# A change to a kernel

A Trainium2 kernel in Tile for eight cores. Each change is traced through the code before it is run; then its result is given, and at the end why.

## The inputs

From the reference program:

~~~python
kernel_name = 'mk_audio_tower_d1_tok_audfeat512_r4_913191'
~~~

The reference program's inputs, by name, type and shape, before any split over the cores:

~~~text
x: bfloat16 [16, 32, 750]
L0_tok_W_ve: bfloat16 [128, 32]
L0_tok_b_ve: bfloat16 [128]
L0_tok_W_lin: bfloat16 [128, 128]
L0_tok_b_lin: bfloat16 [128]
L0_attn_wq: bfloat16 [128, 128]
L0_attn_bq: bfloat16 [128]
L0_attn_wk: bfloat16 [128, 128]
L0_attn_bk: bfloat16 [128]
L0_attn_wv: bfloat16 [128, 128]
L0_attn_bv: bfloat16 [128]
L0_attn_wg: bfloat16 [128, 128]
L0_attn_bg: bfloat16 [128]
L0_ffn_Wr: bfloat16 [128, 8]
L0_ffn_W1: bfloat16 [8, 128, 512]
L0_ffn_b1: bfloat16 [8, 512]
L0_ffn_W2: bfloat16 [8, 512, 128]
L0_ffn_b2: bfloat16 [8, 128]
~~~

## The kernel

This version passes the check below.

~~~python
import numpy as np
import ml_dtypes
import concourse.bass as bass
from concourse import mybir
from concourse.libnrt import PhysicalAddress, logical_to_physical_core_id
from concourse.kernels.custom_comms.operand import get_peer_info
from concourse.kernels.custom_comms.mesh import tile_mesh_allgather_device, tile_mesh_alltoall_device
F32 = mybir.dt.float32
BF = mybir.dt.bfloat16
A = mybir.ActivationFunctionType
OP = mybir.AluOpType
X = mybir.AxisListType.X
GROUPS = [list(range(8))]
NB, T, E, H = 2, 750, 128, 8
C = 125
NCH = 6
NT = 12
CAP = 1024
SLOT = 64
def input_shard_spec():
    return {"x": (("core_a", "core_b", "hbm"), None, None)}
LIM = 11.5
GRID = [0.4, 1.1, 1.25, 1.35, 1.45, 1.6, 2.2]
COARSE, FINE = 1, 4
def _search_consts():
    e = np.array([-LIM] + GRID + [LIM])
    w = np.diff(e)
    steps = [(j + 1) * 8.0 ** -(k + 1) for k in range(COARSE + FINE) for j in range(7)]
    row = np.concatenate([GRID, w[:7], [-LIM], w[1:] - w[:-1], [w[0]], [CAP - 0.5] * 4, [2 * CAP - 1 - 8 * NT * C] * 3, [CAP - 0.5] * 7, steps])
    return np.tile(row, (128, 1)).astype(np.float32)
def _consts():
    gam = 1.0 - 2.0 ** (-5.0 - np.arange(H, dtype=np.float64))
    t = np.arange(T)
    hd = np.repeat(np.arange(H), 16)
    ga = gam[hd]
    qt = 0.25 * ga[:, None] ** (-t[None, :].astype(np.float64))
    vt = np.zeros((128, NCH, 128))
    for n in range(NCH):
        vt[:C, n] = 0.5 * ga[None, :] ** (n * C + np.arange(C)[:, None])
    eye = np.eye(128)
    u = np.full(128, 128.0 ** -0.5)
    w = u - eye[127]
    rot = eye - 2.0 * np.outer(w, w) / (w @ w)
    rot0 = rot.copy()
    rot0[127] = 0.0
    def split(m):
        hi = m.astype(ml_dtypes.bfloat16).astype(np.float64)
        return hi, m - hi
    r0h, r0l = split(rot0.T)
    rh, rl = split(rot)
    mask = np.zeros((128, C))
    mask[:C] = (np.arange(C)[:, None] >= np.arange(C)[None, :])
    incl = (np.arange(128)[:, None] <= np.arange(C)[None, :])
    iota = np.tile(np.repeat(np.arange(1, SLOT + 1), 2), (128, 1))
    bm = (hd[:, None] == hd[None, :]).astype(np.float64)
    eo = np.stack([hd % 2 == 0, hd % 2 == 1], axis=1)
    a = np.concatenate([eye, r0h, r0l, np.full((128, 128), 1.0 / 128), rh, rl, eo], axis=1)
    par = np.stack([np.arange(128) % 2 == 0, np.arange(128) % 2 == 1], axis=1)
    b = np.concatenate([mask, incl, np.ones((128, 128)), iota, bm, par], axis=1)
    bf = ml_dtypes.bfloat16
    return a.astype(bf), b.astype(bf), qt.astype(np.float32), vt.reshape(128, -1).astype(np.float32)
def kernel(tc, ins, outs):
    nc = tc.nc
    out = outs[0]
    v, s, p, g = nc.vector, nc.scalar, nc.tensor, nc.gpsimd
    ca_np, cb_np, qtab_np, vtab_np = _consts()
    d_ca = nc.inline_tensor(ca_np, name="c_a")
    d_cb = nc.inline_tensor(cb_np, name="c_b")
    sc_np = _search_consts()
    d_sc = nc.inline_tensor(sc_np, name="c_sc")
    d_qt = nc.inline_tensor(qtab_np, name="c_qt")
    d_vt = nc.inline_tensor(vtab_np, name="c_vt")
    d_one = nc.inline_tensor(np.ones((1, NB * T), ml_dtypes.bfloat16), name="c_one")
    d_zero = nc.inline_tensor(np.zeros((128, 384), ml_dtypes.bfloat16), name="c_zero")
    nosync = mybir.DependencyInfo(mybir.DependencyClass.NoSync, mybir.DependencyReason.DATA)
    def after(ins, prev, why):
        tc.add_manual_dep(ins.ins, prev.ins.name, nosync, reason=why)
    with tc.sbuf_pool(name="cst", bufs=1) as cp, tc.sbuf_pool(name="wk", bufs=2) as wp:
        def ct(shape, dt, name):
            return cp.tile(shape, dt, name=name)
        xs = ct([64, T], BF, "xs")
        nc.sync.dma_start(out=xs[:], in_=ins["x"].rearrange("b c t -> (b c) t"))
        ca = ct([128, ca_np.shape[1]], BF, "ca")
        nc.scalar.dma_start(out=ca[:], in_=d_ca[:, :])
        wn = ct([128, 5, 128], BF, "wn")
        names = ["L0_tok_W_lin", "L0_attn_wq", "L0_attn_wk", "L0_attn_wv", "L0_attn_wg"]
        nc.sync.dma_start(out=wn[:, 0, :], in_=ins[names[0]][:, :])
        wvez = ct([128, 2, 65], BF, "wvez")
        blz = ct([128, 65], BF, "blz")
        v.memset(wvez[:], 0.0)
        v.memset(blz[:], 0.0)
        for b in range(2):
            nc.sync.dma_start(out=wvez[:, b, 32 * b:32 * b + 32], in_=ins["L0_tok_W_ve"][:, :])
        bve = ct([128, 1], BF, "bve")
        nc.sync.dma_start(out=bve[:], in_=ins["L0_tok_b_ve"].rearrange("(p o) -> p o", o=1))
        wr = ct([128, 8], BF, "wr")
        nc.gpsimd.dma_start(out=wr[:], in_=ins["L0_ffn_Wr"][:, :])
        nc.gpsimd.dma_start(out=blz[:, 64:65], in_=ins["L0_tok_b_lin"].rearrange("(p o) -> p o", o=1))
        for i in range(1, 5):
            nc.sync.dma_start(out=wn[:, i, :], in_=ins[names[i]][:, :])
        wT = ct([128, 4, 128], BF, "wT")
        for i, k in enumerate(["L0_attn_bq", "L0_attn_bk", "L0_attn_bv", "L0_attn_bg"]):
            nc.gpsimd.dma_start(out=wT[127:128, i, :], in_=ins[k].rearrange("(o p) -> o p", o=1))
        xn = ct([128, 2, T], BF, "xn")
        nc.gpsimd.dma_start(out=xn[127:128].rearrange("p b t -> p (b t)"), in_=d_one[:, :])
        cb = ct([128, cb_np.shape[1]], BF, "cb")
        nc.scalar.dma_start(out=cb[:], in_=d_cb[:, :])
        qtab = ct([128, T], F32, "qtab")
        nc.scalar.dma_start(out=qtab[:], in_=d_qt[:, :])
        vtab = ct([128, NCH, 128], F32, "vtab")
        nc.sync.dma_start(out=vtab[:].rearrange("p a t -> p (a t)"), in_=d_vt[:, :])
        rows = ct([40, 128], BF, "rows")
        nc.gpsimd.dma_start(out=rows[0:32], in_=ins["L0_ffn_b1"].rearrange("e (k p) -> (e k) p", p=128))
        nc.gpsimd.dma_start(out=rows[32:40], in_=ins["L0_ffn_b2"][:, :])
        sc = ct([128, sc_np.shape[1]], F32, "sc")
        nc.gpsimd.dma_start(out=sc[:], in_=d_sc[:, :])
        w1 = ct([128, 8, 512], BF, "w1")
        w2 = ct([128, 8, 4, 128], BF, "w2")
        nc.sync.dma_start(out=w1[:], in_=ins["L0_ffn_W1"].rearrange("e d f -> d e f"))
        for e in range(0, 8, 4):
            nc.sync.dma_start(out=w2[:, e:e + 4].rearrange("p e k d -> p (e k) d"),
                              in_=ins["L0_ffn_W2"][e:e + 4].rearrange("e (k p) d -> p (e k) d", p=128))
        every = ct([128, 8, 4, 384], BF, "every")
        nc.sync.dma_start(out=every[:].rearrange("p r g d -> p (r g) d"), in_=d_zero[:, :].unsqueeze(1).to_broadcast([128, 32, 384]))
        every2 = nc.dram_tensor("every2", [128, 8, 4, 384], BF)
        identb = ca[:, 0:128]
        rot0h = ca[:, 128:256]
        rot0l = ca[:, 256:384]
        onesm = ca[:, 384:512]
        roth = ca[:, 512:640]
        rotl = ca[:, 640:768]
        eob = ca[:, 768:770]
        tri = cb[:, 0:C]
        incl = cb[:, C:2 * C]
        o = 2 * C
        oneb2 = cb[:, o:o + 128]
        oneb = cb[:, o:o + C]
        iota = cb[:, o + 128:o + 256]
        bmb = cb[:, o + 256:o + 384]
        parb = cb[:, o + 384:o + 386]
        eps = ct([128, 1], F32, "eps")
        tiny = ct([128, 1], F32, "tiny")
        dum = ct([128, 1], F32, "dum")
        sm = ct([64, T], F32, "sm")
        shl = ct([128, T], BF, "shl")
        smb = ct([65, T], BF, "smb")
        d = ct([64, T], F32, "d")
        nine = ct([64, T], F32, "nine")
        v.memset(eps[:], 1e-5)
        s.activation(dum[:], eps[:], A.Abs_reciprocal_sqrt)
        v.memset(d[:, 0:1], 0.0)
        v.memset(nine[:], 0.9)
        v.memset(smb[64:65, :], 20.0)
        g.memset(tiny[:], 1e-30)
        ini = ct([64, 1], F32, "ini")
        sf = ct([64, T], F32, "sf")
        sb = ct([64, T], F32, "sb")
        v.tensor_tensor(d[:, 1:T], xs[:, 1:T], xs[:, 0:T - 1], OP.subtract)
        v.tensor_scalar(ini[:], d[:, T - 1:T], 10.0, None, OP.mult)
        v.tensor_tensor_scan(sf[:], nine[:], d[:], 0.0, OP.mult, OP.add)
        scan_b = v.tensor_tensor_scan(sb[:, 375:][:, ::-1], nine[:, 375:], d[:, 375:][:, ::-1], ini[:], OP.mult, OP.add)
        v.tensor_tensor(smb[0:64, 375:], sf[:, 375:], sb[:, 375:], OP.add)
        v.tensor_tensor_scan(sb[:, :375][:, ::-1], nine[:, :375], d[:, :375][:, ::-1], sb[:, 375:376], OP.mult, OP.add)
        v.tensor_tensor(smb[0:64, :375], sf[:, :375], sb[:, :375], OP.add)
        wlth = ct([128, 256], BF, "wlth")
        wltl = ct([128, 128], BF, "wltl")
        w2f = ct([65, 2, 128], F32, "w2f")
        w2h = ct([128, 2, 128], BF, "w2h")
        w2l = ct([65, 2, 128], BF, "w2l")
        w2n = ct([65, 2, 128], BF, "w2n")
        wnT = ct([128, 512], BF, "wnT")
        wrc = ct([128, 8], F32, "wrc")
        wr9 = ct([128, 2, 9], BF, "wr9")
        wsq = ct([128, 8], F32, "wsq")
        wnrm = ct([128, 8], F32, "wnrm")
        wrs = ct([128, 8], F32, "wrs")
        onesf = ct([128, 128], F32, "onesf")
        identf = ct([128, 128], F32, "identf")
        eof = ct([128, 2], F32, "eof")
        b1f = ct([128, 8, 4], F32, "b1f")
        b2f = ct([128, 8], F32, "b2f")
        for b in range(2):
            s.copy(wvez[:, b, 64:65], bve[:])
        v.memset(onesf[:], 1.0)
        g.memset(wr9[:], 1.0 / 128)
        g.memset(wr9[:, 1, 8:9], 0.0)
        with tc.psum_pool(name="pw", bufs=1, reuse_waits="tile") as pp:
            pl = pp.tile([128, 256], F32, name="pl")
            pt = pp.tile([128, 4, 128], BF, name="pt")
            p2s = [pp.tile([65, 256], F32, name=f"p2{b}") for b in range(2)]
            pr = pp.tile([128, 16], F32, name="pr")
            p.matmul(pr[:, 0:8], lhsT=onesm, rhs=wr[:], start=True, stop=True, skip_group_check=True)
            v.tensor_tensor(wrc[:], wr[:], pr[:, 0:8], OP.subtract)
            g.tensor_copy(wr9[:, 0, 0:8], wrc[:])
            g.tensor_tensor(wr9[:, 1, 0:8], wrc[:], wr9[:, 0, 0:8], OP.subtract)
            v.tensor_tensor(wsq[:], wrc[:], wrc[:], OP.mult)
            p.matmul(pr[:, 8:16], lhsT=onesf[:], rhs=wsq[:], start=True, stop=True, skip_group_check=True)
            s.activation(wrs[:], pr[:, 8:16], A.Abs_reciprocal_sqrt, bias=tiny[:])
            v.tensor_tensor(wnrm[:], pr[:, 8:16], wrs[:], OP.mult)
            p.matmul(pl[:, 0:128], lhsT=wn[:, 0, :], rhs=identb, start=True, stop=True, skip_group_check=True)
            p.matmul(pl[:, 128:256], lhsT=wn[:, 0, :], rhs=rot0h, start=True, stop=False, skip_group_check=True)
            p.matmul(pl[:, 128:256], lhsT=wn[:, 0, :], rhs=rot0l, start=False, stop=True, skip_group_check=True)
            s.copy(wlth[:], pl[:])
            after(scan_b, v.tensor_tensor(wltl[:], pl[:, 128:256], wlth[:, 128:256], OP.subtract), "weights first")
            for b in range(2):
                p2 = p2s[b]
                p.matmul(p2[:, 0:256], lhsT=blz[:], rhs=ca[:, 0:256], start=True, stop=False, skip_group_check=True)
                p.matmul(p2[:, 128:256], lhsT=blz[:], rhs=rot0l, start=False, stop=False, skip_group_check=True)
                p.matmul(p2[:], lhsT=wvez[:, b, :], rhs=wlth[:], start=False, stop=False, skip_group_check=True)
                p.matmul(p2[:, 128:256], lhsT=wvez[:, b, :], rhs=wltl[:], start=False, stop=True, skip_group_check=True)
                s.mul(w2n[:, b, :], p2[:, 128:256], 0.05)
                s.mul(w2f[:, b, :], p2[:, 0:128], 0.05)
            for i in range(4):
                p.transpose(pt[:, i, :], wn[:, 1 + i, :], identb)
            s.copy(wnT[:].rearrange("p (i e) -> p i e", i=4), pt[:])
        qT = ct([128, 2, T], BF, "qT")
        kT = ct([128, 2, 2, T], BF, "kT")
        gt = ct([128, 2, T], F32, "gt")
        h1T = ct([128, 2, T], F32, "h1T")
        kk = ct([128, NCH, 2, 128], BF, "kk")
        vp = ct([128, NCH, 2, 8, 32], BF, "vp")
        h2T = ct([128, NT, C], BF, "h2T")
        S0 = ct([128, 2, 128], BF, "S0")
        g.memset(vp[:, 3:].rearrange("p n b h d -> p (n b h d)").bitcast(F32), 0.0)
        g.memset(S0[:], 0.0)
        g.tensor_copy(eof[:], eob)
        g.tensor_copy(identf[:], identb)
        g.memset(vp[:, :3].rearrange("p n b h d -> p (n b h d)").bitcast(F32), 0.0)
        for sl in (slice(375, T), slice(0, 375)):
            g.tensor_tensor(sm[:, sl], sf[:, sl], sb[:, sl], OP.add)
            g.tensor_copy(shl[0:64, sl], smb[0:64, sl])
            g.tensor_tensor(shl[64:128, sl], sm[:, sl], smb[0:64, sl], OP.subtract)
            if sl.start:
                g.tensor_copy(w2h[0:64], w2f[0:64])
                g.tensor_copy(w2h[64:128], w2f[0:64])
                g.tensor_tensor(w2l[0:64], w2f[0:64], w2h[0:64], OP.subtract)
                g.tensor_copy(w2l[64:65], w2f[64:65])
        with tc.psum_pool(name="pret", bufs=1, reuse_waits="tile") as pp:
            def bank(tag):
                return pp.tile([128, 512], F32, name=tag, bufs=2 if tag == "x" else 1)
            last = {}
            def chain(key, ins):
                if key in last:
                    after(ins, last[key], "bank order")
                last[key] = ins
            sqs, phs = {}, {}
            def norm_a(hf, b, tag):
                sl = slice(375 * hf, 375 * hf + 375)
                ph = phs[hf, b] = bank(tag)
                p.matmul(ph[:, 0:375], lhsT=w2n[:, b, :], rhs=smb[:, sl], start=True, stop=True)
                sq = sqs[hf, b] = wp.tile([128, 375], BF, name="sq")
                s.activation(sq[:], ph[:, 0:375], A.Square)
            def norm_b(hf, b, tag):
                sl = slice(375 * hf, 375 * hf + 375)
                pv = bank(tag)
                p.matmul(pv[:, 0:375], lhsT=onesm, rhs=sqs[hf, b][:], start=True, stop=True)
                rs = wp.tile([128, 375], F32, name="rs")
                last["rs"] = s.activation(rs[:], pv[:, 0:375], A.Abs_reciprocal_sqrt, bias=eps[:])
                v.tensor_tensor(xn[0:127, b, sl], phs[hf, b][0:127, 0:375], rs[0:127], OP.mult)
            def query(hf, b, tag="x"):
                sl = slice(375 * hf, 375 * hf + 375)
                def mm():
                    ps = bank(tag)
                    p.matmul(ps[:, 0:375], lhsT=wT[:, 0, :], rhs=xn[:, b, sl], start=True, stop=True)
                    return ps
                def ev(ps):
                    v.tensor_tensor(qT[:, b, sl], ps[:, 0:375], qtab[:, sl], OP.mult)
                return mm, ev
            def key(hf, b, tag="x"):
                sl = slice(375 * hf, 375 * hf + 375)
                def mm():
                    ps = bank(tag)
                    p.matmul(ps[:, 0:375], lhsT=wT[:, 1, :], rhs=xn[:, b, sl], start=True, stop=True)
                    return ps
                def ev(ps):
                    s.activation(kT[:, 0, b, sl], ps[:, 0:375], A.Copy, scale=eof[:, 0:1])
                    v.tensor_scalar(kT[:, 1, b, sl], ps[:, 0:375], eof[:, 1:2], None, OP.mult)
                return mm, ev
            def key_value(n, tag="x"):
                def mm():
                    pkv = bank(tag)[:].rearrange("p (b d) -> p b d", b=2)
                    for b in range(2):
                        p.matmul(pkv[:C, b], lhsT=xn[:, b, n * C:(n + 1) * C], rhs=wT[:, 1:3, :].rearrange("p a t -> p (a t)"), start=True, stop=True)
                    return pkv
                def ev(pkv):
                    if n > 0:
                        s.copy(kk[:C, n], pkv[:C, :, 0:128])
                    for e in range(2):
                        v.tensor_tensor(vp[:C, n, :, e::2, 16 * e:16 * e + 16],
                                        pkv[:C, :, 128:256].rearrange("p b (c e d) -> p e b c d", e=2, d=16)[:, e],
                                        vtab[:C, n:n + 1, :].rearrange("p o (c e d) -> p e o c d", e=2, d=16)[:, e].to_broadcast([C, 2, 4, 16]), OP.mult)
                return mm, ev
            def gate(hf, b, tag="x"):
                sl = slice(375 * hf, 375 * hf + 375)
                def mm():
                    pg = bank(tag)
                    p.matmul(pg[:, 0:375], lhsT=wT[:, 3, :], rhs=xn[:, b, sl], start=True, stop=True)
                    return pg
                def ev(pg):
                    th = wp.tile([128, 375], F32, name="th")
                    s.activation(th[:], pg[:, 0:375], A.Tanh, scale=0.5)
                    v.scalar_tensor_tensor(gt[:, b, sl], th[:], 1.0, pg[:, 0:375], OP.add, OP.mult)
                return mm, ev
            def residual(hf, b, tag="x"):
                sl = slice(375 * hf, 375 * hf + 375)
                def mm():
                    ps = bank(tag)
                    p.matmul(ps[:, 0:375], lhsT=w2h[:, b, :], rhs=shl[:, sl], start=True, stop=False)
                    p.matmul(ps[:, 0:375], lhsT=w2l[:, b, :], rhs=smb[:, sl], start=False, stop=True)
                    return ps
                def ev(ps):
                    s.copy(h1T[:, b, sl], ps[:, 0:375])
                return mm, ev
            def expert_biases():
                def mm():
                    pb = bank("x")[:].bitcast(BF)[:, 0:40]
                    p.transpose(pb, rows[:], identb[:40, :40])
                    return pb
                def ev(pb):
                    v.tensor_copy(b1f[:].rearrange("p e k -> p (e k)"), pb[:, 0:32])
                    v.tensor_copy(b2f[:], pb[:, 32:40])
                return mm, ev
            state = {6: S0}
            pss, sts, pos_, h2fs, rts = {}, {}, {}, {}, {}
            def scores(n):
                cs = slice(n * C, (n + 1) * C)
                pss[n] = [bank(f"ps{gi}")[:, 0:4 * C].rearrange("p (b e c) -> p b e c", b=2, e=2) for gi in range(4)]
                for b in range(2):
                    for eo in range(2):
                        for gi in range(4):
                            r = slice(32 * gi, 32 * gi + 32)
                            p.matmul(pss[n][gi][:C, b, eo], lhsT=kT[r, eo, b, cs], rhs=qT[r, b, cs], start=True, stop=True)
                sts[n] = [wp.tile([128, 2, 2, C], BF, name=f"sT{gi}") for gi in range(4)]
            def causal(n, gi):
                sT = sts[n][gi]
                sv, pv_ = sT[:C].rearrange("p a b c -> p (a b) c"), pss[n][gi][:C].rearrange("p a b c -> p (a b) c")
                if gi < 1:
                    v.tensor_tensor(sv, pv_, tri[:C].unsqueeze(1).to_broadcast([C, 4, C]), OP.mult)
                else:
                    s.copy(sv, pv_)
                    g.affine_select(sv, sv, pattern=[[0, 4], [-1, C]], compare_op=OP.is_ge, fill=0.0, base=0, channel_multiplier=1)
            def from_state(n, S):
                cs = slice(n * C, (n + 1) * C)
                po = pos_[n] = bank("po")[:, 0:2 * C].rearrange("p (b c) -> p b c", b=2)
                for b in range(2):
                    chain(("po", n), p.matmul(po[:, b], lhsT=S[:, b, :], rhs=qT[:, b, cs], start=(b == 0), stop=False, skip_group_check=True))
            def add_state(n):
                for b in range(2):
                    chain("kvplg", p.matmul(kvp[:, b, :], lhsT=kk[:C, n, b, :],
                                            rhs=vp[:C, n, b].rearrange("p (c e) d -> p c (e d)", e=2).rearrange("p c (a d) -> p c a d", d=16)[:, :, 0:4:3],
                                            start=(n == NCH - 1 and b == 0), stop=(n == 1), skip_group_check=True))
                S = wp.tile([128, 2, 128], BF, name="S")
                v.tensor_tensor(S[:], kvp, bmb.unsqueeze(1).to_broadcast([128, 2, 128]), OP.mult)
                return S
            def values(n):
                for b in range(2):
                    for eo in range(2):
                        for c in range(4):
                            chain(("po", n), p.matmul(pos_[n][32 * c:32 * c + 32, b], lhsT=vp[:C, n, b, 2 * c + eo, :], rhs=sts[n][c][:C, b, eo, :],
                                                      start=False, stop=(eo == 1), skip_group_check=True))
            def gated(n):
                cs = slice(n * C, (n + 1) * C)
                u = wp.tile([128, 2, C], F32, name="u")
                h2fs[n] = wp.tile([128, 2, C], F32, name="h2f")
                v.tensor_tensor(u[:], pos_[n], gt[:, :, cs], OP.mult)
                v.tensor_tensor(h2fs[n][:], u[:], h1T[:, :, cs], OP.add)
            def parts(n):
                h2f = h2fs[n]
                lo_ = wp.tile([128, 2, C], BF, name="lo_")
                sqh = wp.tile([128, 2, C], BF, name="sqh")
                hi = h2T[:].rearrange("p (b n) c -> p n b c", b=2)[:, n]
                s.copy(hi, h2f[:])
                s.activation(sqh[:], h2f[:], A.Square)
                g.tensor_tensor(lo_[:], h2f[:], hi, OP.subtract)
                rts[n] = (hi, lo_, sqh)
            def router(n):
                hi, lo_, sqh = rts[n]
                for b in range(2):
                    t = b * NCH + n
                    mm = [(hi[:, b], wr9[:, 0], 0, 9), (hi[:, b], wr9[:, 1], 0, 9), (lo_[:, b], wr9[:, 0], 0, 9), (sqh[:, b], onesm[:, 0:1], 9, 10)]
                    for q, (l, r, a0, a1) in enumerate(mm):
                        chain("kvplg", p.matmul(plg[:C, t, a0:a1], lhsT=l, rhs=r, start=False, stop=(q in (2, 3)), skip_group_check=True))
            def issue(units):
                return [(ev, mm()) for mm, ev in units]
            def drain(pending):
                for ev, ps in pending:
                    ev(ps)
            ET = mybir.EngineType
            with tc.manual_schedule(engines={ET.PE, ET.DVE, ET.Activation, ET.Pool}):
                norm_a(1, 0, "ps0")
                norm_a(1, 1, "ps2")
                norm_b(1, 0, "ps1")
                norm_b(1, 1, "ps3")
                pw = bank("po")
                p.matmul(pw[:], lhsT=roth, rhs=wnT[:], start=True, stop=False)
                p.matmul(pw[:], lhsT=rotl, rhs=wnT[:], start=False, stop=True)
                s.copy(wT[0:127].rearrange("p i e -> p (i e)"), pw[0:127])
                norm_a(0, 0, "x")
                norm_a(0, 1, "x")
                drain(issue([query(1, 0, "ps0"), key(1, 0, "ps1"), query(1, 1, "ps2"), key(1, 1, "ps3")]))
                norm_b(0, 0, "po")
                norm_b(0, 1, "kvplg")
                s.activation(dum[:], eps[:], A.Tanh)
                kvplg = bank("kvplg")
                kvp = kvplg[:, 0:256].rearrange("p (b d) -> p b d", b=2)
                plg = kvplg[:, 256:256 + 10 * NT].rearrange("p (t k) -> p t k", k=10)
                drain(issue([key_value(5), gate(1, 0, "ps0"), gate(1, 1, "ps1"), query(0, 0, "ps2"), key(0, 0, "ps3"), query(0, 1), key(0, 1, "po")]))
                late = issue([residual(1, 0), residual(1, 1), gate(0, 0, "po")])
                scores(5)
                drain(late)
                late = issue([gate(0, 1), residual(0, 0), residual(0, 1, "po")])
                for n in range(5, -1, -1):
                    for gi in range(4):
                        causal(n, gi)
                    if n == 5:
                        drain(late)
                    if n == 0:
                        s.activation(dum[:], eps[:], A.Abs_reciprocal_sqrt)
                    one = issue([key_value(n - 1)] if n > 0 else []) + issue([expert_biases()] if n == 2 else [])
                    if n < 5:
                        gated(n + 1)
                    if n > 0:
                        scores(n - 1)
                    if n < 4:
                        router(n + 2)
                    if n > 0:
                        state[n] = add_state(n)
                    drain(one)
                    if n < 5:
                        parts(n + 1)
                    from_state(n, state[n + 1])
                    values(n)
                gated(0)
                router(1)
                parts(0)
                router(0)
            lg = ct([128, 8, NT + 1], F32, "lg")
            lgl = lg[:C, :, 0:NT]
            mean = ct([128, NT], F32, "mean")
            var = ct([128, NT], F32, "var")
            rs2 = ct([128, NT], F32, "rs2")
            nmr = ct([128, NT], F32, "nmr")
            plt = plg.rearrange("p t k -> p k t")
            g.memset(lg[:], -1e30)
            g.tensor_copy(lg[:, :, NT:NT + 1], wnrm[:].unsqueeze(2))
            v.tensor_copy(mean[:C], plt[:C, 8])
            v.tensor_tensor(var[:C], mean[:C], mean[:C], OP.mult)
            v.tensor_tensor(var[:C], plt[:C, 9], var[:C], OP.subtract)
            s.activation(rs2[:C], var[:C], A.Abs_reciprocal_sqrt, bias=eps[:C])
            v.tensor_tensor(lgl, plt[:C, 0:8], rs2[:C].unsqueeze(1).to_broadcast([C, 8, NT]), OP.mult)
            v.scalar_tensor_tensor(nmr[:C], mean[:C], -1.0, rs2[:C], OP.mult, OP.mult)
        le = ct([128, 8, NT + 1], F32, "le")
        tile_mesh_alltoall_device(tc, le[:], lg[:], replica_groups=GROUPS)
        E_ = ct([128, NT, 8, 4], BF, "E_")
        rl = ct([128, 8, NT], F32, "rl")
        ev = E_[:C].rearrange("p t e q -> p q e t")
        g.tensor_copy(ev[:, 1], lgl)
        g.tensor_tensor(rl[:C], lgl, ev[:, 1], OP.subtract)
        g.tensor_copy(ev[:, 2], rl[:C])
        g.tensor_tensor(ev[:, 3], rl[:C], ev[:, 2], OP.subtract)
        lev = le[:C, :, 0:NT]
        nrm = le[:, 0, NT:NT + 1]
        lo = ct([128, 1], F32, "lo")
        wid = ct([128, 1], F32, "wid")
        th = ct([128, 7], F32, "th")
        nth = ct([128, 7], F32, "nth")
        nlo = ct([128, 1], F32, "nlo")
        cnt = ct([128, 7], BF, "cnt")
        pas = ct([128, 8], F32, "pas")
        pas2 = ct([128, 8], F32, "pas2")
        num = ct([128, 1], F32, "num")
        gs = ct([128, 16], F32, "gs")
        jst = ct([128, COARSE + FINE, 7], F32, "jst")
        res = ct([128, 2, 4], F32, "res")
        allr = ct([128, 2, 8, 4], F32, "allr")
        v.memset(res[:], 0.0)
        v.memset(pas[:], 1.0)
        cvec = sc[:, 23:30]
        P = ct([128, NT, 4, SLOT, 2], BF, "P")
        PT = ct([128, 4, NT, C], BF, "PT")
        XT = ct([128, 8, 4, SLOT], BF, "XT")
        YT = ct([128, 4, 4, SLOT, 2], BF, "YT")
        Y = ct([128, 4, 4, 128], BF, "Y")
        ob = ct([128, 4, 384], BF, "ob")
        v.memset(ob[:], 0.0)
        wt = ct([128, 8, NT], F32, "wt")
        mkb = ct([128, 8, 4, 3], BF, "mkb")
        cmb = ct([128, 8, 4, 3], BF, "cmb")
        posm = ct([128, NT, 8], F32, "posm")
        sE = ct([128, 4, 4, 2, 4], F32, "sE")
        lw = ct([128, 4, 8], F32, "lw")
        wv = ct([128, 4, 8], F32, "wv")
        cm = ct([128, 4, 8], F32, "cm")
        ws = ct([128, 4, 4], F32, "ws")
        posb = ct([128, NT, 8], BF, "posb")
        cmx = ct([128, 1], F32, "cmx")
        cmi = ct([128, 1], mybir.dt.int32, "cmi")
        with tc.psum_pool(name="pf", bufs=1) as pp, tc.sbuf_pool(name="hp", bufs=2) as hp:
            pq = pp.tile([128, 512], F32, name="pq")
            xf = ct([128, NT, 128], BF, "xf")
            def normalized():
                for t0 in range(0, NT, 4):
                    pxt = pp.tile([128, 512], F32, name="pg", bufs=3)[:].bitcast(BF).rearrange("p (g d) -> p g d", d=128)
                    for t in range(t0, t0 + 4):
                        p.transpose(pxt[:C, t - t0, :], h2T[:, t, :], identb)
                        if t % 2:
                            s.activation(xf[:C, t, :], pxt[:C, t - t0, :], A.Identity, scale=rs2[:C, t:t + 1], bias=nmr[:C, t:t + 1])
                        else:
                            v.tensor_scalar(xf[:C, t, :], pxt[:C, t - t0, :], mean[:C, t:t + 1], rs2[:C, t:t + 1], OP.subtract, OP.mult)
            def count(k, plan):
                for jj, c in enumerate(plan):
                  scr = hp.tile([128, 8, NT], BF, name="scr" + c)
                  with nc.allow_low_precision(reason="integers up to 96 are exact in bfloat16"):
                    if c == "s":
                        s.activation(scr[:C], lev, A.Sign, bias=nth[:C, jj:jj + 1], accum_out=cnt[:C, jj:jj + 1])
                    else:
                        (v if c == "v" else g).tensor_scalar(scr[:C], lev, th[:C, jj:jj + 1], None, OP.is_ge, OP.add, accum_out=cnt[:C, jj:jj + 1])
                pc = pq[:, 8 * (k % 2):8 * (k % 2) + 7]
                p.matmul(pc, lhsT=oneb2[:C], rhs=cnt[:C], start=True, stop=True, skip_group_check=True)
                return pc
            def uniform(k, plan):
                first = v.tensor_scalar(th[:], jst[:, k], lo[:], None, OP.add)
                if "s" in plan:
                    v.tensor_scalar(nth[:, 4:7], th[:, 4:7], -1.0, None, OP.mult)
                pc = count(k, plan)
                v.scalar_tensor_tensor(pas2[:, 0:7], pc, 1.0, sc[:, 23:30] if "s" in plan else sc[:, 30:37], OP.mult, OP.is_ge, accum_out=num[:])
                return first, v.scalar_tensor_tensor(lo[:], num[:], jst[:, k, 0:1], lo[:], OP.mult, OP.add)
            v.tensor_scalar(th[:], sc[:, 0:7], nrm, None, OP.mult)
            v.tensor_scalar(gs[:], sc[:, 7:23], nrm, None, OP.mult)
            v.tensor_scalar(nth[:], th[:], -1.0, None, OP.mult)
            pc = count(1, "vvvvsss")
            mx1 = ct([128, 1], F32, "mx1")
            m2 = ct([1, 1], F32, "m2")
            nm = ct([128, 1], F32, "nm")
            ex = ct([128, 8, NT], F32, "ex")
            es = ct([128, 1], F32, "es")
            v.tensor_reduce(mx1[:C], lev, mybir.AxisListType.XY, OP.max)
            p.transpose(pq[0:1, 256:256 + C], mx1[:C, :], identf[:C, :C])
            v.tensor_tensor(pas[:, 0:7], pc, cvec, OP.is_ge)
            v.scalar_tensor_tensor(pas2[:], pas[:], 1.0, gs[:, 8:16], OP.mult, OP.mult, accum_out=wid[:])
            v.scalar_tensor_tensor(pas2[:], pas[:], 1.0, gs[:, 0:8], OP.mult, OP.mult, accum_out=lo[:])
            v.tensor_scalar(jst[:].rearrange("p k j -> p (k j)"), sc[:, 37:], wid[:], None, OP.mult)
            for k in range(COARSE):
                uniform(k, "vvvvsss")
            v.tensor_reduce(m2[:], pq[0:1, 256:256 + C], X, OP.max)
            p.matmul(pq[:, 400:401], lhsT=onesf[0:1, :], rhs=m2[:], start=True, stop=True, skip_group_check=True)
            v.tensor_copy(res[:, 0, 1:2], pq[:, 400:401])
            v.tensor_scalar(nm[:], res[:, 0, 1:2], -1.0, None, OP.mult)
            s.activation(ex[:C], lev, A.Exp, bias=nm[:C], accum_out=es[:C])
            p.matmul(pq[:, 402:403], lhsT=onesf[:C, :], rhs=es[:C], start=True, stop=True, skip_group_check=True)
            v.reciprocal(res[:, 0, 2:3], pq[:, 402:403])
            v.tensor_copy(res[:, 0, 0:1], lo[:])
            tile_mesh_allgather_device(tc, allr[:, 0], res[:, 0], "R p f -> S p R f", replica_groups=GROUPS)
            early = uniform(COARSE, "vvvvsss")[1]
            v.tensor_tensor(wt[:C], lgl, allr[:C, 0, :, 1:2].to_broadcast([C, 8, NT]), OP.subtract)
            ex_ins = s.activation(wt[:C], wt[:C], A.Exp)
            v.tensor_tensor(ev[:, 0], wt[:C], allr[:C, 0, :, 2:3].to_broadcast([C, 8, NT]), OP.mult)
            normalized()
            v.memset(cmb[:C, :, :, 0:1], 0.0)
            mkv = mkb[:C].rearrange("p e g i -> p e (g i)")
            after(s.activation(dum[:], eps[:], A.Gelu), ex_ins, "one table switch")
            mk_ins = v.tensor_tensor(mkv, lgl, allr[:C, 0, :, 0:1].to_broadcast([C, 8, NT]), OP.is_ge)
            after(mk_ins, early, "a round in the exchange's shadow")
            v.tensor_copy(cmb[:C, :, :, 1:2], mkb[:C, :, :, 0:1])
            v.tensor_tensor(cmb[:C, :, :, 2:3], mkb[:C, :, :, 0:1], mkb[:C, :, :, 1:2], OP.add)
            def positions(ps):
                p.matmul(ps[:C], lhsT=incl[:C], rhs=mkb[:C].rearrange("p e g i -> p (e g i)"), start=True, stop=False, skip_group_check=True)
                p.matmul(ps[:C], lhsT=oneb[:C], rhs=cmb[:C].rearrange("p e g i -> p (e g i)"), start=False, stop=True, skip_group_check=True)
                return ps[:C].rearrange("p (e t) -> p e t", e=8)
            v.tensor_tensor(posb[:C].rearrange("p t e -> p e t"), positions(pq[:, 128:224]), mkv, OP.mult)
            pcn = pq[0:1, 224:256].rearrange("p (e g) -> p e g", e=8)
            p.matmul(pcn, lhsT=oneb[:C, 0:1], rhs=cmb[:C, :, :, 2], start=True, stop=False, skip_group_check=True)
            p.matmul(pcn, lhsT=oneb[:C, 0:1], rhs=mkb[:C, :, :, 2], start=False, stop=True, skip_group_check=True)
            v.tensor_reduce(res[0:1, 1, 1:2], pcn, mybir.AxisListType.XY, OP.max)
            def pairs(x, t):
                return x[:C, t, :].rearrange("p (j o e) -> p j o e", o=1, e=2).to_broadcast([C, 4, SLOT, 2])
            def gather(pp):
                for gr in range(4):
                    pg = pp.tile([128, 512], F32, name="pg", bufs=3)
                    for i in range(3):
                        t = gr * 3 + i
                        last["P"] = v.tensor_tensor(P[:C, t], iota[:C].rearrange("p (o c e) -> p o c e", o=1, e=2).to_broadcast([C, 4, SLOT, 2]),
                                        pairs(posb, t), OP.is_equal)
                        p.matmul(pg[:], lhsT=xf[:C, t, :], rhs=P[:C, t].rearrange("p j c e -> p (j c e)"), start=(i == 0), stop=(i == 2))
                    s.copy(XT[:, :, gr, :].rearrange("p (j e) c -> p j e c", e=2), pg[:].rearrange("p (j c e) -> p j e c", j=4, e=2))
            def rounds(first, pp, hp):
                pE = pp.tile([128, 512], F32, name="pg", bufs=3)[:, 0:384].rearrange("p (i g j k) -> p i g j k", i=3, g=4, j=4)
                def spread(t):
                    ppt = pp.tile([128, 512], F32, name="pg", bufs=3)[:].bitcast(BF).rearrange("p (g d) -> p g d", d=128)
                    for j in range(4):
                        p.transpose(ppt[:, j, :C], P[:C, t, j].rearrange("p c e -> p (c e)"), identb[:C, :C])
                    v.tensor_copy(PT[:, :, t, :], ppt[:, 0:4, :C])
                    for j in range(4):
                        p.matmul(pE[:, t % 3, t // 3, j, :], lhsT=P[:C, t, j].rearrange("p c e -> p (c e)"),
                                 rhs=E_[:C, t, 2 * j:2 * j + 2, :].rearrange("p e q -> p (e q)"), start=True, stop=True, skip_group_check=True)
                def slot_data():
                    v.tensor_reduce(sE[:].rearrange("p g j e q -> p (g j e q)"), pE.rearrange("p i g j k -> p (g j k) i"), X, OP.add)
                    sv = sE[:].rearrange("p g j e q -> p q g (j e)")
                    g.tensor_tensor(lw[:], sv[:, 1], sv[:, 2], OP.add)
                    g.tensor_tensor(lw[:], lw[:], sv[:, 3], OP.add)
                    g.tensor_tensor(wv[:].rearrange("p g (j e) -> p (g j) e", e=2), sE[:, :, :, :, 0].rearrange("p g j e -> p (g j) e"),
                                    parb.unsqueeze(1).to_broadcast([128, 16, 2]), OP.mult)
                def weights():
                    v.tensor_tensor(cm[:], lw[:], allr[:, 1, :, 0:1].rearrange("p e o -> p o e").to_broadcast([128, 4, 8]), OP.is_ge)
                    v.tensor_tensor(cm[:], cm[:], wv[:], OP.mult)
                    cv = cm[:].rearrange("p g (j e) -> p e g j", e=2)
                    last["ws"] = v.tensor_tensor(ws[:], cv[:, 0], cv[:, 1], OP.add)
                def expert(e):
                    hh = hp.tile([128, 4, 256], BF, name="hh")
                    xe = XT[:, e].rearrange("p g c -> p (g c)")
                    for k in range(4):
                        if k % 2 == 0:
                            pu = pp.tile([128, 2, 256], F32, name="pu", bufs=2)
                        p.matmul(pu[:, k % 2], lhsT=w1[:, e, k * 128:(k + 1) * 128], rhs=xe, start=True, stop=True)
                        s.activation(hh[:, k, :], pu[:, k % 2], A.Gelu, bias=b1f[:, e, k:k + 1])
                    py = pp.tile([128, 256], F32, name="py")
                    for k in range(4):
                        p.matmul(py[:], lhsT=w2[:, e, k, :], rhs=hh[:, k, :], start=(k == 0), stop=(k == 3))
                    j = e // 2
                    yt = v.tensor_scalar(YT[:, j, :, :, e % 2], py[:].rearrange("p (g c) -> p g c", g=4), b2f[:, e:e + 1], None, OP.add)
                    if first and e >= 4:
                        after(yt, last["ws"], "weights before the last experts")
                def scaled(j):
                    if j % 2 == 0:
                        last["pyt"] = pp.tile([128, 512], F32, name="pyt")
                    pyt = last["pyt"][:].bitcast(BF).rearrange("p (j g d) -> p j g d", j=2, d=128)[:, j % 2]
                    for gr in range(4):
                        p.transpose(pyt[:, gr, :], YT[:, j, gr].rearrange("p c e -> p (c e)"), identb)
                    v.tensor_tensor(Y[:, :, j, :], pyt[:, 0:4], ws[:, :, j:j + 1].to_broadcast([128, 4, 128]), OP.mult)
                def combine(acc, j):
                    for gr in range(4):
                        for jj in range(3):
                            chain(("acc", gr), p.matmul(acc[gr][:C, 128 * jj:128 * jj + 128], lhsT=PT[:, j, 3 * gr:3 * gr + 3, :].rearrange("p t c -> p (t c)")[:, jj::3],
                                                        rhs=Y[:, gr, j, :], start=(j == 0 and jj == 0 and not first), stop=(j == 3), skip_group_check=True))
                for e in range(4):
                    expert(e)
                    for t in range(3 * e, 3 * e + 3):
                        spread(t)
                slot_data()
                weights()
                scaled(0)
                scaled(1)
                expert(4)
                expert(5)
                scaled(2)
                expert(6)
                expert(7)
                scaled(3)
                acc = [pp.tile([128, 512], F32, name="pq" if gr == 3 else "pg", bufs=1 if gr == 3 else 3) for gr in range(4)]
                if first:
                    for gr in range(4):
                        for jj in range(3):
                            chain(("acc", gr), p.matmul(acc[gr][:C, 128 * jj:128 * jj + 128], lhsT=h2T[:, 3 * gr:3 * gr + 3, :].rearrange("p t c -> p (t c)")[:, jj::3],
                                                        rhs=identb, start=(jj == 0), stop=False, skip_group_check=True))
                for j in range(4):
                    combine(acc, j)
                for gr in range(4):
                    if first:
                        (s.copy if gr % 2 else v.tensor_copy)(ob[:C, gr, :], acc[gr][:C, 0:384])
                    else:
                        v.tensor_tensor(ob[:C, gr, :], ob[:C, gr, :], acc[gr][:C, 0:384], OP.add)
            gather(pp)
            for k in range(COARSE + 1, COARSE + FINE):
                head, _ = uniform(k, "vvvvsss" if k < COARSE + 2 else "vvvvvvv")
                after(head, last["P"], "dispatch first")
            v.tensor_copy(res[:, 1, 0:1], lo[:])
            tile_mesh_allgather_device(tc, allr[:, 1], res[:, 1], "R p f -> S p R f", replica_groups=GROUPS)
            rounds(True, pp, hp)
            v.tensor_reduce(cmi[0:1], allr[0:1, 1, :, 1], X, OP.max)
        def store(gr, source):
            o = out.rearrange("(r b) (h p q) d -> b h p r (q d)", b=2, h=2, q=3)[gr // 2, gr % 2]
            nc.scalar.dma_start(out=o[:, 0], in_=ob[:C, gr])
            nc.sync.dma_start(out=o[:, 1:8], in_=source[:C, 1:8, gr])
        def send(cc, target, sems):
            for arm in tc.SwitchCoreId([mybir.EngineType.Pool], n=128):
                r = arm.logical % 8
                if r:
                    q = get_peer_info(arm.pa, PhysicalAddress.from_phys(logical_to_physical_core_id(arm.logical - r)))
                    for gr in range(4):
                        cc.remote_dma(target[:C, r, gr], ob[:C, gr], remote_sem=sems[gr], pid=q.peer_pid,
                                      routing_id=q.peer_routing_id, dma_engine_mask=q.peer_dma_mask)
                else:
                    for gr in range(4):
                        cc.wait_inc(sems[gr], 80, acquire=[target[:, :, gr]])
            for gr in range(4):
                store(gr, target)
        with tc.collective(replica_groups=GROUPS, shared_outs=[every[:], every2[:]], sems=8) as cc:
            cc.wait_entry_barrier(synchronizes=[every[:], every2[:]])
            send(cc, every, cc.sems[0:4])
            most = nc.values_load(cmi[0:1, 0:1], min_val=0, max_val=3 * C)
            with tc.If(most > SLOT):
                with tc.psum_pool(name="po2", bufs=1) as pp, tc.sbuf_pool(name="hp2", bufs=2) as hp:
                    v.tensor_tensor(posm[:C].rearrange("p t e -> p e t"), positions(pp.tile([128, 512], F32, name="pq")[:, 0:96]), mkv, OP.mult)
                    for r in range(1, -(-3 * C // SLOT)):
                        v.tensor_scalar(posb[:C], posm[:C], -float(SLOT * r), None, OP.add)
                        gather(pp)
                        rounds(False, pp, hp)
                send(cc, every2, cc.sems[4:8])
~~~

## The check

Each version is built for the chip and then run in the instruction-level simulator with its race detector on. The run must end, and the outputs must be finite and agree with the reference within bounds. A version can fail by a data race, a semaphore race, a deadlock, NaN or inf, wrong values, a read of memory that it has not written, or a refusal by the build. The simulator fills memory that was never written with NaN and refuses most reads of bytes that still belong to an earlier tile. Tile gives a tile its slot at its first write; tiles of one tag take their slots in the order in which the code first writes them, while other ready work may be reordered; a deadlock over slots is found when the kernel is built.

## Change 1, to the kernel above

~~~diff
--- before.py
+++ after.py
@@ -549,7 +549,7 @@
             s.activation(ex[:C], lev, A.Exp, bias=nm[:C], accum_out=es[:C])
             p.matmul(pq[:, 402:403], lhsT=onesf[:C, :], rhs=es[:C], start=True, stop=True, skip_group_check=True)
             v.reciprocal(res[:, 0, 2:3], pq[:, 402:403])
-            v.tensor_copy(res[:, 0, 0:1], lo[:])
+            v.tensor_scalar(res[:, 0, 0:1], lo[:], -3.0, None, OP.add)
             tile_mesh_allgather_device(tc, allr[:, 0], res[:, 0], "R p f -> S p R f", replica_groups=GROUPS)
             early = uniform(COARSE, "vvvvsss")[1]
             v.tensor_tensor(wt[:C], lgl, allr[:C, 0, :, 1:2].to_broadcast([C, 8, NT]), OP.subtract)
@@ -682,11 +682,11 @@
                 else:
                     for gr in range(4):
                         cc.wait_inc(sems[gr], 80, acquire=[target[:, :, gr]])
-            for gr in range(4):
-                store(gr, target)
         with tc.collective(replica_groups=GROUPS, shared_outs=[every[:], every2[:]], sems=8) as cc:
             cc.wait_entry_barrier(synchronizes=[every[:], every2[:]])
             send(cc, every, cc.sems[0:4])
+            for gr in range(4):
+                store(gr, every)
             most = nc.values_load(cmi[0:1, 0:1], min_val=0, max_val=3 * C)
             with tc.If(most > SLOT):
                 with tc.psum_pool(name="po2", bufs=1) as pp, tc.sbuf_pool(name="hp2", bufs=2) as hp:
@@ -696,3 +696,6 @@
                         gather(pp)
                         rounds(False, pp, hp)
                 send(cc, every2, cc.sems[4:8])
+                with tc.If(nc.partition_id() == 0):
+                    for gr in range(4):
+                        store(gr, every2)
~~~

### Trace

1. Hunks, in order.
- Hunk 1: the candidate threshold `res[:, 0, 0:1]` (F32, [128,1]) becomes `lo - 3.0` instead of `lo`; it travels to `allr[:, 0]`.
- Hunk 2: `store` leaves `send` and is called after the first send with `every`. It touches `out`, `ob`, `every`.
- Hunk 3: `store(gr, every2)` runs inside a nested `tc.If(nc.partition_id() == 0)` after the second send.

2. Operands of hunk 1. `v.tensor_scalar(res[:, 0, 0:1], lo[:], -3.0, None, OP.add)` has one SBUF input and an immediate, F32 to F32. The Trainium skill's scalar-operand rule allows an fp32 immediate. `lo` was last written by `uniform(0)`, and `res` was memset. Legal.

3. Does the shift change which tokens count? `mk_ins` compares `lgl` with `allr[:C, 0, :, 0:1]`, so `mkb` becomes a superset. The search variable `lo` is untouched: the remaining rounds refine it and `v.tensor_copy(res[:, 1, 0:1], lo[:])` sends the final value. `weights()` tests `lw` against `allr[:, 1, :, 0:1]`, so an extra candidate gets `cm = 0` and weight 0. An empty slot has `wv = 0`, hence 0 too. The selection is unchanged provided every candidate is visited.

4. Are they all visited? A group has 3 × 125 = 375 tokens per expert, with SLOT 64. Round 0 matches positions 1..64. `range(1, -(-375 // 64))` is 1..5, so the last round covers 321..384. `posm` is F32 and subtracts 64r before the bf16 write. For r = 1, position 65 gives 1 and 128 gives 64, both exact. For r = 5, 375 gives 55. Unselected tokens give -64r and match nothing. In round 0 a position above 256 may round in bf16, but stays far from 1..64. Covered.

5. Do cores agree on the branch? `pcn` adds `cmb[...,2]` (two tiles) and `mkb[...,2]`, at most 375, equal to `max_val`. `cmi` is the maximum over all eight `allr[0:1, 1, :, 1]`, hence equal everywhere. All enter or all skip, so the second sends and waits pair up on `cc.sems[4:8]`, disjoint from the first four. The 80 per semaphore is the first send's count, with the same peers and similarly shaped slices.

6. The overflow body is now likely to execute. PSUM in `po2`: pq 1, pg 3, pu 2, py 1, pyt 1, which is 8 banks, after `pf` has closed. `positions` uses `pq`, freed after `posm`; `acc[3]` reuses it. The pg tiles rotate: `pE` is held until `slot_data`, while the other two serve `spread`; `acc[0..2]` come after both. No cycle.

7. Accumulation with `first=False`: `start` holds at j = 0, jj = 0 and clears the bank's bits; jj = 1, 2 then overwrite their own columns, and later j add. `chain(("acc", gr), ...)` fixes that order. Then `ob = ob + acc`. A token not in a round adds 0, so only real expert contributions cause another bf16 rounding. Slight loss, no gross error.

8. Can `ob` be rewritten while the first remote DMA or store reads it? The stores are ordinary traced DMAs, so the WAR edge is Tile's. For `cc.remote_dma(target..., ob[:C, gr], ...)` the local release lies in the collective helper, which is left out; the read is passed as an operand, and the printed lines show no untracked access.

9. Hunk 2: the calls still follow the arms with `cc.wait_inc(sems[gr], 80, acquire=[target[:, :, gr]])`. On core 0 `every` has arrived; on the others it holds the zeros from `d_zero`. The same reads in the same order.

10. Hunk 3: who writes `every2`? Only peers r = 1..7, into core 0's copy, `[:C, r, gr]`. The store reads `[:C, 1:8, gr]`: exactly those bytes, after the acquire. On other cores `every2` is never written; an unguarded store would read NaN there, and the new guard prevents it. Those cores keep their round-0 `out`, with zeros in the seven slices from others even on the plain path, so the full result can only be core 0's.

11. Does the guard unbalance anything? It holds only local DMAs on the scalar and sync queues; sends and waits remain outside it. Rewriting `out` follows the earlier store of the same bytes, with an output dependency for Tile. How the builder lowers a nested `If` on `nc.partition_id()` is not shown.

12. Forecast: the lowered threshold most likely drives the overflow path, whose arithmetic closes in steps 3 to 7. The riskiest new access is the read of `every2`, closed by `wait_inc` with its acquire and by the core-0 guard. Remaining risk lies in unseen handling of `ob` under the remote DMA and of the nested branch. A pass is expected.

Verdict before the run: it passes the check (chance of passing: 70 in 100).

### Result

The version passed the check.

## Why change 1 passed

A near version produced NaN or inf:

~~~text
concourse.bass_interp.WorkerFailure: Worker process crashed during simulation: 2 (exit code 1), 3 (exit code 1), 4 (exit code 1), 5 (exit code 1), 6 (exit code 1), 7 (exit code 1), 8 (exit code 1)
Worker 2 raised bass_rust.NonfiniteError: every2 has 336000 nan elements, 100%
(The other workers' errors are in this exception's `raised`, and on stderr.)
~~~

From that version to this one:

~~~diff
--- before.py
+++ after.py
@@ -683,9 +683,9 @@
                     for gr in range(4):
                         cc.wait_inc(sems[gr], 80, acquire=[target[:, :, gr]])
-            for gr in range(4):
-                store(gr, target)
         with tc.collective(replica_groups=GROUPS, shared_outs=[every[:], every2[:]], sems=8) as cc:
             cc.wait_entry_barrier(synchronizes=[every[:], every2[:]])
             send(cc, every, cc.sems[0:4])
+            for gr in range(4):
+                store(gr, every)
             most = nc.values_load(cmi[0:1, 0:1], min_val=0, max_val=3 * C)
             with tc.If(most > SLOT):
@@ -697,2 +697,5 @@
                         rounds(False, pp, hp)
                 send(cc, every2, cc.sems[4:8])
+                with tc.If(nc.partition_id() == 0):
+                    for gr in range(4):
+                        store(gr, every2)
~~~

The change could most easily have broken in the overflow branch, at the reads of `every2`. Only the arms with `r` from 1 to 7 write it, through `cc.remote_dma(target[:C, r, gr], ...)`, and they address `arm.logical - r`, which is core 0. On the other seven cores nothing ever fills `every2`.

In the near version `store(gr, target)` stood in `send`, so every core ran `store(gr, every2)`, and on all but core 0 its `source[:C, 1:8, gr]` was unwritten. The message reports 336000 NaN elements for worker 2, which is 125 × 7 × 384, one such slice; workers 2 to 8 all crashed, and the errors of 3 to 8 are not printed. These are likely cores 1 to 7. Worker 1 is not listed.

Now the second store sits under `tc.If(nc.partition_id() == 0)`. The first stays on all cores and is safe, because `every` was zero-filled from `d_zero`.

On core 0, `wait_inc` itself holds nothing. It is `acquire=[target[:, :, gr]]` that makes the later read of `every2` wait for 80, and a dependent after the join waits for the largest count over the arms.

The rule that decides, that bytes must be written on the core that reads them, comes from the check and the message. The -3.0 shift is harmless because `weights()` tests the final `lo`.

On a chip. No chip run of this version is shown, and a pass in the simulator leaves that open.

The trace in hindsight. Step 10 decided it: it named the writers of `every2`, the seven cores left unwritten and the guard. Recounted: 375 tokens, rounds 1 to 5, position 375 mapping to 55, and eight banks all hold.

The near version does not differ in the shift or the round loop, and its message arises only inside the branch, so the overflow path was entered under the same threshold. The pass therefore settles in the simulator two points of step 12, the nested branch and the likely overflow.

Step 8 rested on left-out lines of the collective helper, and step 11 on unprinted lowering. The pass shows no race in the simulator but not how either works.

To carry over. When a store of a receive buffer is reached by all cores but only one core is sent data, check on each core who wrote those bytes, separately for a zero-filled buffer and one that has no initial fill.
